# A change to a kernel

A Trainium2 kernel in raw Bass. Each change is traced through the code before it is run; then its result is given, and at the end why.

## The inputs

From the reference program:

~~~python
kernel_name = 'mk_xattn_ffn_d2_seqx_r8_51dac0'
~~~

The reference program's inputs, by name, type and shape:

~~~text
x: float32 [128, 64, 128]
ctx_1024: float32 [128, 64, 128]
L0_xattn_Wq: float32 [128, 128]
L0_xattn_bq: float32 [128]
L0_xattn_Wk: float32 [128, 128]
L0_xattn_bk: float32 [128]
L0_xattn_Wv: float32 [128, 128]
L0_xattn_bv: float32 [128]
L0_xattn_Wo: float32 [128, 128]
L0_xattn_bo: float32 [128]
L0_xattn_Wg: float32 [128, 1]
L0_xattn_ln_q_g: float32 [128]
L0_xattn_ln_q_b: float32 [128]
L0_xattn_ln_kv_g: float32 [128]
L0_xattn_ln_kv_b: float32 [128]
L0_xattn_ln_o_g: float32 [128]
L0_xattn_ln_o_b: float32 [128]
L0_ffn_w1_w: float32 [512, 128]
L0_ffn_w1_s: float32 [512]
L0_ffn_w2_w: float32 [512, 128]
L0_ffn_w2_s: float32 [512]
L0_ffn_h1_w: float32 [512, 512]
L0_ffn_h1_s: float32 [512]
L0_ffn_h2_w: float32 [512, 512]
L0_ffn_h2_s: float32 [512]
L0_ffn_w3_w: float32 [128, 512]
L0_ffn_w3_s: float32 [128]
L1_xattn_w_q: float32 [128, 128]
L1_xattn_b_q: float32 [128]
L1_xattn_w_k: float32 [128, 128]
L1_xattn_b_k: float32 [128]
L1_xattn_w_v: float32 [128, 128]
L1_xattn_b_v: float32 [128]
L1_xattn_w_o: float32 [128, 128]
L1_xattn_b_o: float32 [128]
L1_ffn_W1: float32 [128, 512]
L1_ffn_b1: float32 [512]
L1_ffn_W2: float32 [512, 128]
L1_ffn_b2: float32 [128]
~~~

## The kernel

This version passes the check below. Parts that the changes do not touch are left out, as marked.

~~~python
from contextlib import ExitStack
import concourse.bass as bass
from concourse import mybir
ALU = mybir.AluOpType
ACT = mybir.ActivationFunctionType
AX = mybir.AxisListType
F32 = mybir.dt.float32
F32R = mybir.dt.float32r
P = 128
EPS = 1e-5
HEADS = 16
HEAD_DIM = 8
# ... lines 13 to 18 stand in the diff
        return
    eng.wait_ge(sem, count)
def span(i, width):
    return slice(i * width, (i + 1) * width) if isinstance(i, int) else bass.ds(i * width, width)
class Steps:
    def __init__(self, total, lead, lag, unroll):
        self.total, self.first, self.last, self.unroll = total, -lead, total + lag, unroll
        self.lo = -(-lag // unroll) * unroll
        self.hi = (total - lead) // unroll * unroll
    def run(self, eng, step):
        for j in range(self.first, self.lo):
            step(j, j % self.unroll)
        with eng.Fori(self.lo, self.hi, self.unroll) as base:
            for u in range(self.unroll):
                step(base + u, u)
        for j in range(self.hi, self.last):
            step(j, j % self.unroll)
    def on(self, i):
        return not isinstance(i, int) or 0 <= i < self.total
def column(a):
    return a.rearrange("(p a) -> p a", a=1)
def row_everywhere(a):
    return a.rearrange("(a n) -> a n", a=1).to_broadcast([P, P])
def prepare(nc, t, a):
    with ExitStack() as ctx:
        def sb(name, shape, dt=F32):
            return ctx.enter_context(nc.sbuf_tensor(name, shape, dt))
        def sem(name):
            return ctx.enter_context(nc.semaphore(name))
# ... lines 48 to 53 left out
        rows = sb("rows", [P, 3, P])
        sums = sb("sums", [P, 4])
        vb = sb("vb", [P, 2])
        vb_wide = sb("vb_wide", [P, 2, P])
        ps = ctx.enter_context(nc.psum_tensor("prep_ps", [P, 4, 512], F32))
        ps_b = ctx.enter_context(nc.psum_tensor("prep_ps_b", [P, 512], F32))
        ps_r = ctx.enter_context(nc.psum_tensor("prep_ps_r", [P, 2, 512], F32))
        ld_small, ld_l, ld_x, ld_c = sem("ld_small"), sem("ld_l"), sem("ld_x"), sem("ld_c")
# ... lines 62 to 67 stand in the diff
        bias_ps, bias_row_ps = sem("bias_ps"), sem("bias_row_ps")
        vb_ready = sem("vb_ready")
        chain = sem("prep_chain")
# ... lines 71 to 73 left out
        GROUPS = [("w1", 0), ("w2", 0)] + [("h1", c) for c in range(4)] + [("h2", c) for c in range(4)] + [("w3", 0)]
        with nc.Block() as block:
            @block.sync
            def _(sp):
# ... lines 78 to 83 left out
                xv = a["x"].rearrange("(t b) s d -> (b s) t d", b=PER_TILE)
                cv = a["ctx_1024"].rearrange("(t b) s d -> (b s) t d", b=PER_TILE)
                xs = t.x[:, :].rearrange("p (t d) -> p t d", d=P)
                cs = t.ctx[:, :].rearrange("p (t d) -> p t d", d=P)
# ... lines 88 to 93 left out
            def _(act):
# ... lines 95 to 98 left out
                act.dma_start(rows[:, 0, :], row_everywhere(a["L0_xattn_Wg"].rearrange("d a -> (d a)"))).then_inc(ld_small, 16)
                act.dma_start(rows[:, 1, :], row_everywhere(a["L0_xattn_ln_q_g"])).then_inc(ld_small, 16)
                act.dma_start(rows[:, 2, :], row_everywhere(a["L0_xattn_ln_q_b"])).then_inc(ld_small, 16)
                act.dma_start(t.bias_row[:, 0, :], row_everywhere(a["L0_xattn_bo"])).then_inc(ld_small, 16)
                act.dma_start(t.bias_row[:, 1, :], row_everywhere(a["L1_xattn_b_o"])).then_inc(ld_small, 16)
# ... lines 104 to 112 left out
                for g in range(11):
                    act.wait_ge(turned, g + 1)
                    act.activation(t.w_hi[:, g, :], ps[:, g % 4, :], ACT.Copy).then_inc(hi_taken, 1)
                act.wait_ge(turned, 12)
                for n in (0, 1, 3):
                    act.activation(t.wa[:, 1, n, :], ps[:, 3, n * P:(n + 1) * P], ACT.Copy)
                act.activation(t.wa[:, 1, 2, :].rearrange("p (q c d) -> p q c d", q=2, d=HEAD_DIM),
                               ps[:, 3, 2 * P:3 * P].rearrange("p (c q d) -> p q c d", q=2, d=HEAD_DIM), ACT.Copy).then_inc(l1_taken, 1)
                act.wait_ge(ld_w, 32)
                act.activation(t.f1_hi[:, 0, :], raw_w1[:, :, :], ACT.Copy)
                act.activation(t.f1_hi[:, 1, :], raw_w2[:, :, :], ACT.Copy).then_inc(hi_taken, 1)
            @block.gpsimd
            def _(pool):
# ... lines 126 to 130 left out
                                       .rearrange("(r p) i -> p r i", p=P)).then_inc(ld_raw[s], 16)
                pool.dma_start(raw[:, 10, :, :], a["L0_ffn_w3_w"].rearrange("p (c i) -> p c i", i=P)).then_inc(ld_raw[4], 16)
                pool.dma_start(raw_w1[:, :, :], a["L1_ffn_W1"].rearrange("p (o i) -> p o i", i=P)).then_inc(ld_w, 16)
# ... lines 134 to 143 stand in the diff
                                        base=0, pattern=[[-HEAD_DIM, HEADS]], channel_multiplier=1).then_inc(consts_ready, 1)
                pool.wait_ge(consts_ready, 1)
                nc.gpsimd.affine_select(out=t.head_mask[:, :], in_=t.head_mask[:, :], compare_op=ALU.is_ge, fill=0.0,
                                        base=HEAD_DIM - 1, pattern=[[HEAD_DIM, HEADS]], channel_multiplier=-1).then_inc(consts_ready, 1)
            @block.tensor
            def _(pe):
# ... lines 150 to 155 left out
                for g in range(11):
# ... lines 157 to 161 left out
                    for r in range(4):
                        last = nc.tensor.transpose(ps[:, g % 4, r * P:(r + 1) * P], raw[:, g, r, :], t.ident[:, :])
# ... lines 164 to 166 left out
                for r in range(4):
                    last = nc.tensor.transpose(ps[:, 3, r * P:(r + 1) * P], raw_l1[:, r, :], t.ident[:, :])
                last.then_inc(turned, 1)
                pe.wait_ge(vb_ready, 1)
                nc.tensor.matmul(ps_r[:, 0, 0:P], vb_wide[:, 0, :], raw_l0[:, 3, :], start=True, stop=True)
                pe.wait_ge(l1_taken, 1)
                nc.tensor.matmul(ps_r[:, 1, 0:P], vb_wide[:, 1, :], t.wa[:, 1, 3, :], start=True, stop=True).then_inc(bias_row_ps, 1)
# ... lines 174 to 184 stand in the diff
                nc.vector.tensor_scalar(t.wa[:, 0, 1, :], raw_l0[:, 1, :], cols[:, 5:6], None, ALU.mult)
                by_half = "p (q c d) -> p q c d", "p (c q d) -> p q c d"
                nc.vector.tensor_scalar(t.wa[:, 0, 2, :].rearrange(by_half[0], q=2, d=HEAD_DIM),
                                        raw_l0[:, 2, :].rearrange(by_half[1], q=2, d=HEAD_DIM), cols[:, 5:6], None, ALU.mult)
                nc.vector.tensor_copy(t.wa[:, 0, 3, :], raw_l0[:, 3, :])
                nc.vector.tensor_tensor(t.gate_w[:, :], rows[:, 0, :], rows[:, 1, :], ALU.mult)
                nc.vector.tensor_tensor_reduce(out=vb_wide[:, 0, :], in0=rows[:, 0, :], in1=rows[:, 2, :], scale=1.0, scalar=0.0,
                                               op0=ALU.mult, op1=ALU.add, accum_out=sums[:, 0:1]).then_inc(chain, 1)
                dve.wait_ge(chain, 1)
                nc.vector.tensor_scalar(t.gate_nb[:, :], sums[:, 0:1], -1.0, None, ALU.mult)
                dve.wait_ge(bias_ps, 1)
                nc.vector.tensor_tensor(sums[:, 1:2], ps_b[:, 0:1], cols[:, 0:1], ALU.add)
                nc.vector.tensor_tensor(t.qk_bias[:, 0, 1:2], ps_b[:, 1:2], cols[:, 1:2], ALU.add)
                nc.vector.tensor_tensor(vb[:, 0:1], ps_b[:, 2:3], cols[:, 2:3], ALU.add)
                nc.vector.tensor_copy(vb[:, 1:2], cols[:, 9:10])
                nc.vector.tensor_scalar(t.qk_bias[:, 1, 0:1], cols[:, 7:8], s, None, ALU.mult)
                nc.vector.tensor_copy(t.qk_bias[:, 1, 1:2], cols[:, 8:9]).then_inc(chain, 1)
                dve.wait_ge(chain, 2)
                nc.vector.tensor_scalar(t.qk_bias[:, 0, 0:1], sums[:, 1:2], s, None, ALU.mult)
                nc.vector.tensor_copy(vb_wide[:, :, :], vb[:, :].unsqueeze(2).to_broadcast([P, 2, P])).then_inc(vb_ready, 1)
                for g in range(11):
                    dve.wait_ge(hi_taken, g + 1)
                    nc.vector.tensor_tensor(t.w_lo[:, g, :], ps[:, g % 4, :], t.w_hi[:, g, :].bitcast(F32), ALU.subtract).then_inc(lo_taken, 1)
                dve.wait_ge(hi_taken, 12)
                nc.vector.tensor_tensor(t.f1_lo[:, 0, :], raw_w1[:, :, :].rearrange("p o i -> p (o i)"),
                                        t.f1_hi[:, 0, :].bitcast(F32), ALU.subtract)
                nc.vector.tensor_tensor(t.f1_lo[:, 1, :], raw_w2[:, :, :].rearrange("p o i -> p (o i)"),
                                        t.f1_hi[:, 1, :].bitcast(F32), ALU.subtract)
                dve.wait_ge(bias_row_ps, 1)
                nc.vector.tensor_tensor(t.bias_row[:, 0, :], t.bias_row[:, 0, :], ps_r[:, 0, 0:P], ALU.add)
                nc.vector.tensor_tensor(t.bias_row[:, 1, :], t.bias_row[:, 1, :], ps_r[:, 1, 0:P], ALU.add)
                nc.vector.tensor_scalar(t.wa[:, 1, 0, :], t.wa[:, 1, 0, :], s, None, ALU.mult)
# ... lines 217 to 223 stand in the diff
        def sb(name, shape, dt=F32):
            return ctx.enter_context(nc.sbuf_tensor(f"{name}{layer}", shape, dt))
        def psum(name, n=1):
            return ctx.enter_context(nc.psum_tensor(f"{name}{layer}", [P, 512 * n], F32))
        def sem(name):
# ... lines 229 to 236 stand in the diff
        k_t = sb("k_t", [P, UNROLL, P])
        k_heads = sb("k_heads", [P, 2, HEADS, P])
# ... lines 239 to 245 stand in the diff
            gate_exp = sb("gate_exp", [P, UNROLL])
            gate = sb("gate", [P, UNROLL])
            gate_prod = sb("gate_prod", [P, P])
            y = sb("y", [P, 2, P])
# ... lines 250 to 257 stand in the diff
        ps_pt = psum("ps_pt", 2)
        ps_in = psum("ps_in")
        ps_qkv = psum("ps_qkv")
        ps_o = psum("ps_o")
        ps_y = psum("ps_y")
# ... lines 263 to 270 stand in the diff
        k_taken = sem("k_taken")
        qkv_taken = sem("qkv_taken")
        k_heads_ready = sem("k_heads_ready")
        scores_done = sem("scores_done")
        top_ready = sem("top_ready")
        shifted = sem("shifted")
        exp_done = sem("exp_done")
# ... lines 278 to 297 stand in the diff
                def step(j, u):
                    if on(j):
                        wait(pe, qkv_taken, j + 1)
                        wait(pe, k_heads_ready, j + 1)
                        wait(pe, shifted, j)
                        for half in range(2):
                            for b in range(PER_TILE):
                                last = nc.tensor.matmul(
                                    ps_s[b * SEQ:(b + 1) * SEQ, half * 512:(half + 1) * 512],
                                    q_t[:, u, b * SEQ:(b + 1) * SEQ],
# ... lines 308 to 322 stand in the diff
                        wait(pe, prob_t_taken, i)
                        for hp in range(PAIRS):
                            last = nc.tensor.transpose(ps_pt[:, hp * P:(hp + 1) * P],
                                                       prob[:, s % 2, hp * P:(hp + 1) * P], t.ident[:, :])
                        last.then_inc(prob_t_done, 1)
                    i, s = j + 2, (u + 2) % UNROLL
                    if on(i):
                        wait(pe, in_t_taken, i + 1)
                        wait(pe, qkv_taken, i)
                        nc.tensor.matmul(ps_qkv[:, P:2 * P], wk, turned[:, s % 2, 1, :], start=True, stop=True)
                        nc.tensor.matmul(ps_qkv[:, 0:P], wq, turned[:, s % 2, 0, :], start=True, stop=True)
                        for b in range(PER_TILE):
                            for h2 in range(2):
                                last = nc.tensor.matmul(
                                    ps_qkv[h2 * SEQ:(h2 + 1) * SEQ, 2 * P + b * SEQ:2 * P + (b + 1) * SEQ],
# ... lines 338 to 381 stand in the diff
                        wait(act, pv_done, i - 1)
                        nc.scalar.activation(prob_t[:, s % 2, :, :], ps_pt[:, :].rearrange("p (n d) -> p n d", n=PAIRS),
                                             ACT.Copy).then_inc(prob_t_taken, 1)
                    i, s = j + 2, (u + 2) % UNROLL
                    if on(i):
                        wait(act, qkv_done, i + 1)
                        wait(act, k_heads_ready, i - 3)
                        nc.scalar.activation(k_t[:, s, :], ps_qkv[:, P:2 * P], ACT.Identity,
                                             bias=t.qk_bias[:, layer, 1:2]).then_inc(k_taken, 1)
                        wait(act, scores_done, i - 3)
                        nc.scalar.activation(q_t[:, s, :], ps_qkv[:, 0:P], ACT.Identity,
                                             bias=t.qk_bias[:, layer, 0:1], scale=1.0)
# ... lines 394 to 411 stand in the diff
                def step(j, u):
                    i, s = j + 1, (u + 1) % UNROLL
                    if on(i):
                        wait(pool, k_taken, i + 1)
                        wait(pool, scores_done, i - 1)
                        nc.gpsimd.tensor_tensor(k_heads[:, s % 2, :, :],
                                                k_t[:, s, :].unsqueeze(1).to_broadcast([P, HEADS, P]),
# ... lines 419 to 436 stand in the diff
                steps.run(pool, step)
# ... lines 438 to 457 stand in the diff
                                                       scale=1.0, scalar=0.0, op0=ALU.mult, op1=ALU.add,
# ... lines 459 to 473 stand in the diff
                        nc.vector.tensor_tensor(prob[:, u % 2, :].rearrange("p (h k) -> p h k", h=HEADS),
# ... lines 475 to 528 stand in the diff
    nc.tensor.matmul(out, w_hi, x_lo, start=False, stop=False)
    return nc.tensor.matmul(out, w_hi, x_hi, start=False, stop=last)
CHUNK_TILES = 4
CHUNK = CHUNK_TILES * P
def feed_forward(nc, t, layer):
    three = layer == 0
    N = t.tiles // CHUNK_TILES
    steps = Steps(N, lead=2, lag=2, unroll=1)
    on = steps.on
    with ExitStack() as ctx:
        def sb(name, shape, dt=F32):
            return ctx.enter_context(nc.sbuf_tensor(f"f{name}{layer}", shape, dt))
        def psum(name, n=1):
            return ctx.enter_context(nc.psum_tensor(f"f{name}{layer}", [P, 512 * n], F32))
        def sem(name):
            return ctx.enter_context(nc.semaphore(f"f{name}{layer}"))
        stats = sb("stats", [P, CHUNK_TILES, 6])
        moments = sb("moments", [P, CHUNK_TILES, 2])
        spread = sb("spread", [P, CHUNK_TILES])
        rstd = sb("rstd", [P, CHUNK_TILES])
        normed = sb("normed", [P, CHUNK_TILES, P])
# ... lines 550 to 555 left out
        out_t = sb("out_t", [P, CHUNK])
        ps = psum("ps", 6)
        ps_in = psum("ps_in")
        ps_out = psum("ps_out")
        stats_chain = sem("stats_chain")
        spread_ready = sem("spread_ready")
        rstd_ready = sem("rstd_ready")
        norm_ready = sem("norm_ready")
        in_t_done = sem("in_t_done")
# ... lines 565 to 574 left out
        x_done = sem("x_done")
# ... lines 576 to 582 left out
        with nc.Block() as block:
            @block.tensor
            def _(pe):
                def turn_in(i):
                    if on(i):
                        wait(pe, norm_ready, i + 1)
                        wait(pe, x_lo_ready, i)
                        for k in range(CHUNK_TILES):
                            last = nc.tensor.transpose(ps_in[:, k * P:(k + 1) * P], normed[:, k, :], t.ident[:, :])
                        last.then_inc(in_t_done, 1)
# ... lines 593 to 630 left out
                def down(i):
# ... lines 632 to 634 left out
                    wait(pe, x_done, i)
# ... lines 636 to 661 left out
            def _(act):
                def hidden(i, level, func, scale=None, bias=None):
                    for o in range(4):
# ... lines 665 to 673 left out
                        nc.scalar.activation(h[:, o % 2, :], bank(o), func,
                                             scale=scale[:, o:o + 1] if scale is not None else 1.0,
                                             bias=bias[:, o:o + 1] if bias is not None else 0.0).then_inc(act_ready[level], 1)
                        split_hi(i, level, o)
                def split_hi(i, level, o):
                    wait(act, act_ready[level], 4 * i + o + 1)
                    wait(act, *readers(i, level))
                    nc.scalar.activation(h_hi[level][:, o, :], h[:, o % 2, :], ACT.Copy).then_inc(hi_ready[level], 1)
# ... lines 682 to 685 left out
                def take_in(i):
                    if on(i):
                        wait(act, in_t_done, i + 1)
                        wait(act, done[0], 4 * i)
                        nc.scalar.activation(x_hi[:, :], ps_in[:, :], ACT.Copy).then_inc(x_hi_ready, 1)
                def take_out(i):
                    if on(i):
                        wait(act, out_done, i + 1)
                        wait(act, back_done, i)
                        if three:
                            nc.scalar.activation(out_t[:, :], ps_out[:, :], ACT.Copy, scale=t.s3[:, 0:1]).then_inc(out_taken, 1)
                        else:
                            nc.scalar.activation(out_t[:, :], ps_out[:, :], ACT.Identity, bias=t.b2[:, 0:1]).then_inc(out_taken, 1)
                def silu_stage(i):
                    if not on(i):
                        return
                    for o in range(4):
                        wait(act, done[0], 4 * i + o + 1)
                        wait(act, act_ready[0], 4 * i + o - 1)
                        nc.scalar.activation(silu[:, o % 2, :], bank(2 * (o % 3)), ACT.Silu,
                                             scale=t.s[:, 0, o:o + 1]).then_inc(silu_ready, 1)
# ... lines 707 to 724 left out
            def _(pool):
                def step(j, u):
                    if on(j + 2):
                        wait(pool, spread_ready, j + 3)
                        wait(pool, norm_ready, j + 2)
                        nc.gpsimd.tensor_tensor(rstd[:, :], spread[:, :], t.minus_half[:, 0:CHUNK_TILES], ALU.pow).then_inc(rstd_ready, 1)
                steps.run(pool, step)
            @block.vector
            def _(dve):
                def split_lo(i, level, o):
                    wait(dve, hi_ready[level], 4 * i + o + 1)
                    nc.vector.tensor_tensor(h_lo[level][:, o, :], h[:, o % 2, :], h_hi[level][:, o, :].bitcast(F32),
                                            ALU.subtract).then_inc(lo_ready[level], 1)
# ... lines 738 to 742 left out
                def moments_of(i):
# ... lines 744 to 747 left out
                    wait(dve, rstd_ready, i)
                    nc.vector.tensor_scalar(spread[:, :], moments[:, :, 1], EPS, None, ALU.add).then_inc(spread_ready, 1)
                def normalise(i):
                    if not on(i):
                        return
                    wait(dve, rstd_ready, i + 1)
                    wait(dve, in_t_done, i)
                    for k in range(CHUNK_TILES):
                        last = nc.vector.tensor_scalar(normed[:, k, :], t.x[:, span(i * CHUNK_TILES + k, P)], moments[:, k, 0:1],
                                                       rstd[:, k:k + 1], ALU.subtract, ALU.mult)
                    last.then_inc(norm_ready, 1)
                def split_in(i):
                    if on(i):
                        wait(dve, x_hi_ready, i + 1)
                        wait(dve, done[0], 4 * i)
                        nc.vector.tensor_tensor(x_lo[:, :], ps_in[:, :], x_hi[:, :].bitcast(F32), ALU.subtract).then_inc(x_lo_ready, 1)
                def product_stage(i):
                    if not on(i):
                        return
                    for o in range(4):
                        wait(dve, silu_ready, 4 * i + o + 1)
                        wait(dve, *((lo_ready[0], 4 * i + o - 1) if o > 1 else (lo_ready[1], 4 * i)))
                        nc.vector.scalar_tensor_tensor(out=h[:, o % 2, :], in0=bank(2 * (o % 3) + 1), scalar=t.s[:, 1, o:o + 1],
                                                       in1=silu[:, o % 2, :], op0=ALU.mult, op1=ALU.mult).then_inc(act_ready[0], 1)
# ... lines 772 to 774 left out
                def residual(i):
                    if on(i):
                        wait(dve, back_done, i + 1)
                        nc.vector.tensor_tensor(t.x[:, span(i, CHUNK)], ps_out[:, :], t.x[:, span(i, CHUNK)], ALU.add).then_inc(x_done, 1)
# ... lines 779 to 802 left out
                steps.run(dve, step)
            @block.sync
            def _(sp):
# ... lines 806 to 808 left out
                with sp.Fori(0, N) as i:
                    wait(sp, x_done, i + 1)
                    sp.dma_start(t.out.rearrange("(t b) s d -> (b s) t d", b=PER_TILE)[:, bass.ds(i * CHUNK_TILES, CHUNK_TILES), :],
# ... lines 812 to 815 left out
def two_layer_xattn_ffn(nc, a, out):
    with ExitStack() as ctx:
        def sb(name, shape, dt=F32):
            return ctx.enter_context(nc.sbuf_tensor(name, shape, dt))
        t = Tensors()
        t.out = out
        t.tiles = a["x"].shape[0] // PER_TILE
        t.x = sb("x_res", [P, t.tiles * P])
# ... lines 824 to 832 stand in the diff
        t.ln_o_g = sb("ln_o_g", [P, P])
        t.ln_o_b = sb("ln_o_b", [P, P])
        t.gate_w = sb("gate_w", [P, P])
        t.gate_nb = sb("gate_nb", [P, 1])
# ... lines 837 to 864 left out
~~~

## The check

Each version is built for the chip and then run in the instruction-level simulator with its race detector on. The run must end, and the outputs must be finite and agree with the reference within bounds. A version can fail by a data race, a semaphore race, a deadlock, NaN or inf, wrong values, a read of memory that it has not written, or a refusal by the build. The simulator fills memory that was never written with NaN and refuses most reads of bytes that still belong to an earlier tile.

## Change 1, to the kernel above

~~~diff
--- before.py
+++ after.py
@@ -13,6 +13,7 @@
 SEQ = 64
 PER_TILE = P // SEQ
 PAIRS = HEADS // 2
+PAIR_COLS = 32
 UNROLL = 4
 def wait(eng, sem, count):
     if isinstance(count, int) and count <= 0:
@@ -62,6 +63,7 @@
         ld_raw = [sem(f"ld_raw{g}") for g in range(5)]
         ld_w = sem("ld_w")
         ident_zero, ident_ready, consts_ready = sem("ident_zero"), sem("ident_ready"), sem("consts_ready")
+        v_zero = sem("v_zero")
         turned = sem("turned")
         hi_taken, lo_taken = sem("hi_taken"), sem("lo_taken")
         l1_taken = sem("l1_taken")
@@ -134,10 +136,9 @@
                 pool.dma_start(raw_w2[:, :, :], a["L1_ffn_W2"].rearrange("(c p) o -> p c o", p=P)).then_inc(ld_w, 16)
                 nc.gpsimd.memset(t.ident[:, :], 0.0).then_inc(ident_zero, 1)
                 nc.gpsimd.memset(t.head_mask[:, :], 1.0).then_inc(ident_zero, 1)
-                nc.gpsimd.memset(t.ones_of_pair[:, :, :], 0.0).then_inc(ident_zero, 1)
                 nc.gpsimd.memset(t.minus_half[:, :], -0.5)
-                nc.gpsimd.memset(t.v_by_pair[:, :, :, :], 0.0)
-                pool.wait_ge(ident_zero, 3)
+                nc.gpsimd.memset(t.v_by_pair[:, :, :, :], 0.0).then_inc(v_zero, 1)
+                pool.wait_ge(ident_zero, 2)
                 nc.gpsimd.affine_select(out=t.ident[:, :], in_=t.ident[:, :], compare_op=ALU.not_equal, fill=1.0,
                                         base=0, pattern=[[-1, P]], channel_multiplier=1).then_inc(ident_ready, 1)
                 nc.gpsimd.affine_select(out=t.head_mask[:, :], in_=t.head_mask[:, :], compare_op=ALU.is_ge, fill=0.0,
@@ -174,11 +175,10 @@
             @block.vector
             def _(dve):
                 s = float(HEAD_DIM) ** -0.5
-                dve.wait_ge(ident_zero, 3)
-                for parity in range(2):
-                    for h2 in range(2):
-                        c0 = parity * 16 + h2 * HEAD_DIM
-                        nc.vector.memset(t.ones_of_pair[h2 * SEQ:(h2 + 1) * SEQ, parity, c0:c0 + HEAD_DIM], 1.0)
+                dve.wait_ge(v_zero, 1)
+                for h2 in range(2):
+                    c0 = 2 * HEAD_DIM + h2
+                    nc.vector.memset(t.v_by_pair[h2 * SEQ:(h2 + 1) * SEQ, :, :, c0:c0 + 1], 1.0)
                 dve.wait_ge(ld_l, 128)
                 dve.wait_ge(ld_small, 16 * 24)
                 nc.vector.tensor_scalar(t.wa[:, 0, 0, :], raw_l0[:, 0, :], cols[:, 3:4], s, ALU.mult, ALU.mult)
@@ -217,7 +217,7 @@
 def attention(nc, t, layer):
     gated = layer == 0
     T = t.tiles
-    steps = Steps(T, lead=5, lag=5, unroll=UNROLL)
+    steps = Steps(T, lead=5, lag=7, unroll=UNROLL)
     on = steps.on
     wq, wk, wv, wo = (t.wa[:, layer, n, :] for n in range(4))
     with ExitStack() as ctx:
@@ -229,8 +229,9 @@
             return ctx.enter_context(nc.semaphore(f"{name}{layer}"))
         stats = sb("stats", [P, UNROLL, 2, 6])
         moments = sb("moments", [P, UNROLL, 2, 2])
-        spread = sb("spread", [P, UNROLL, 2])
-        rstd = sb("rstd", [P, UNROLL, 2])
+        spread = sb("spread", [P, UNROLL, 3])
+        rstd = sb("rstd", [P, UNROLL, 3])
+        offset = sb("offset", [P, UNROLL, 2])
         normed = sb("normed", [P, UNROLL, 2, P])
         turned = sb("turned", [P, 2, 2, P])
         q_t = sb("q_t", [P, UNROLL, P])
@@ -239,7 +240,9 @@
         top = sb("top", [P, 2, HEADS])
         prob = sb("prob", [P, 2, HEADS * SEQ])
         prob_t = sb("prob_t", [P, 2, PAIRS, P])
-        rden = sb("rden", [P, P])
+        sums_t = sb("sums_t", [P, 2, 2, P])
+        rden = sb("rden", [P, 2, PAIRS, 2])
+        heads_out = sb("heads_out", [P, 2, P])
         out_t = sb("out_t", [P, 2, P])
         if gated:
             gate_in = sb("gate_in", [P, UNROLL])
@@ -250,8 +253,6 @@
             y_stats = sb("y_stats", [P, 6])
             y_moments = sb("y_moments", [P, UNROLL, 2])
             y_tmp = sb("y_tmp", [P, UNROLL])
-            y_spread = sb("y_spread", [P, UNROLL])
-            y_rstd = sb("y_rstd", [P, UNROLL])
             y_scale = sb("y_scale", [P, 1])
             y_gain = sb("y_gain", [P, P])
         ps_s = psum("ps_s", 2)
@@ -263,8 +264,8 @@
         ln_chain = sem("ln_chain")
         spread_ready = sem("spread_ready")
         rstd_ready = sem("rstd_ready")
+        offset_ready = sem("offset_ready")
         norm_ready = sem("norm_ready")
-        ctx_ready = sem("ctx_ready")
         in_t_done = sem("in_t_done")
         in_t_taken = sem("in_t_taken")
         qkv_done = sem("qkv_done")
@@ -278,20 +279,27 @@
         prob_t_done = sem("prob_t_done")
         prob_t_taken = sem("prob_t_taken")
         pv_done = sem("pv_done")
+        sums_taken = sem("sums_taken")
+        sums_back = sem("sums_back")
         rden_ready = sem("rden_ready")
+        heads_ready = sem("heads_ready")
+        heads_t_done = sem("heads_t_done")
         out_t_ready = sem("out_t_ready")
         y_done = sem("y_done")
         y_taken = sem("y_taken")
         biased = sem("biased")
-        z_prod = sem("z_prod")
         z_ready = sem("z_ready")
         gate_exp_ready = sem("gate_exp_ready")
         y_chain = sem("y_chain")
         y_spread_ready = sem("y_spread_ready")
-        y_rstd_ready = sem("y_rstd_ready")
         y2_chain = sem("y2_chain")
         x_done = sem("x_done")
         closing_row = t.ln_o_b[:, :] if gated else t.bias_row[:, 1, :]
+        NORMS = 2 if gated else 1
+        def upto(count):
+            return min(count, T) if isinstance(count, int) else count
+        def rstd_step(j):
+            return j + 6
         with nc.Block() as block:
             @block.tensor
             def _(pe):
@@ -308,15 +316,28 @@
                                     k_heads[:, u % 2, half * 8:(half + 1) * 8, b * SEQ:(b + 1) * SEQ],
                                     start=True, stop=True)
                         last.then_inc(scores_done, 1)
+                    i, s = j - 2, (u - 2) % UNROLL
+                    if on(i):
+                        wait(pe, sums_taken, i + 1)
+                        wait(pe, heads_ready, i)
+                        wait(pe, in_t_taken, upto(j + 3))
+                        for half in range(2):
+                            last = nc.tensor.transpose(ps_in[:, (2 + half) * P:(3 + half) * P], sums_t[:, s % 2, half, :], t.ident[:, :])
+                        last.then_inc(sums_back, 1)
                     i, s = j + 3, (u + 3) % UNROLL
                     if on(i):
                         wait(pe, norm_ready, i + 1)
-                        if not gated:
-                            wait(pe, ctx_ready, i + 1)
                         wait(pe, in_t_taken, i)
+                        wait(pe, heads_ready, j - 2)
                         for n in range(2):
                             last = nc.tensor.transpose(ps_in[:, n * P:(n + 1) * P], normed[:, s, n, :], t.ident[:, :])
                         last.then_inc(in_t_done, 1)
+                    i, s = j - 3, (u - 3) % UNROLL
+                    if on(i):
+                        wait(pe, heads_ready, i + 1)
+                        wait(pe, out_t_ready, i)
+                        wait(pe, sums_taken, upto(j - 1))
+                        nc.tensor.transpose(ps_o[:, 2 * P:3 * P], heads_out[:, s % 2, :], t.ident[:, :]).then_inc(heads_t_done, 1)
                     i, s = j - 1, (u - 1) % UNROLL
                     if on(i):
                         wait(pe, exp_done, i + 1)
@@ -338,44 +359,40 @@
                                     turned[:, s % 2, 1, b * SEQ:(b + 1) * SEQ],
                                     wv[:, h2 * SEQ:(h2 + 1) * SEQ], start=True, stop=True)
                         last.then_inc(qkv_done, 1)
-                    i, s = j - 1, (u - 1) % UNROLL
-                    if on(i):
-                        wait(pe, prob_t_taken, i + 1)
-                        wait(pe, out_t_ready, i)
-                        for b in range(PER_TILE):
-                            for parity in range(2):
-                                for c in range(4):
-                                    hp = 2 * c + parity
-                                    nc.tensor.matmul(ps_o[32 * c:32 * c + 32, b * SEQ:(b + 1) * SEQ],
-                                                     t.v_by_pair[:, s, 4 * b + c, parity * 32:parity * 32 + 32],
-                                                     prob_t[:, s % 2, hp, b * SEQ:(b + 1) * SEQ],
-                                                     start=(parity == 0), stop=(parity == 1))
-                        for parity in range(2):
-                            for c in range(4):
-                                last = nc.tensor.matmul(ps_o[32 * c:32 * c + 32, P:2 * P],
-                                                        t.ones_of_pair[:, parity, :],
-                                                        prob_t[:, s % 2, 2 * c + parity, :],
-                                                        start=(parity == 0), stop=(parity == 1))
-                        last.then_inc(pv_done, 1)
-                    i, s = j - 2, (u - 2) % UNROLL
+                    i, s = j - 4, u
                     if on(i):
                         wait(pe, out_t_ready, i + 1)
                         wait(pe, y_taken, i)
                         nc.tensor.matmul(ps_y[:, 0:P], out_t[:, s % 2, :], wo, start=True, stop=True).then_inc(y_done, 1)
+                    i, s = j - 1, (u - 1) % UNROLL
+                    if on(i):
+                        wait(pe, prob_t_taken, i + 1)
+                        wait(pe, sums_taken, i)
+                        wait(pe, out_t_ready, j - 2)
+                        for b in range(PER_TILE):
+                            for half in range(2):
+                                for c in range(4):
+                                    hp = 4 * half + c
+                                    last = nc.tensor.matmul(
+                                        ps_o[PAIR_COLS * c:PAIR_COLS * (c + 1), half * P + b * SEQ:half * P + (b + 1) * SEQ],
+                                        t.v_by_pair[:, s, b * PAIRS + hp, :],
+                                        prob_t[:, s % 2, hp, b * SEQ:(b + 1) * SEQ], start=True, stop=True)
+                        last.then_inc(pv_done, 1)
                 steps.run(pe, step)
             @block.scalar
             def _(act):
                 def step(j, u):
-                    if not gated and on(j + 4):
-                        i, s = j + 4, u
-                        wait(act, in_t_done, i - 3)
-                        nc.scalar.activation(normed[:, s, 1, :], t.ctx[:, span(i, P)], ACT.Copy).then_inc(ctx_ready, 1)
                     i, s = j + 3, (u + 3) % UNROLL
                     if on(i):
                         wait(act, in_t_done, i + 1)
                         wait(act, qkv_done, i - 1)
                         nc.scalar.activation(turned[:, s % 2, :, :], ps_in[:, 0:2 * P].rearrange("p (n d) -> p n d", n=2),
                                              ACT.Copy).then_inc(in_t_taken, 1)
+                    i, s = j - 3, (u - 3) % UNROLL
+                    if on(i):
+                        wait(act, heads_t_done, i + 1)
+                        wait(act, y_done, i - 1)
+                        nc.scalar.activation(out_t[:, s % 2, :], ps_o[:, 2 * P:3 * P], ACT.Copy).then_inc(out_t_ready, 1)
                     i, s = j - 1, (u - 1) % UNROLL
                     if on(i):
                         wait(act, prob_t_done, i + 1)
@@ -394,18 +411,38 @@
                         wait(act, pv_done, i - 3)
                         for h2 in range(2):
                             rows = slice(h2 * SEQ, (h2 + 1) * SEQ)
-                            src = ps_qkv[rows, 2 * P:3 * P].rearrange("p (c r d) -> p c r d", r=2, d=HEAD_DIM)
-                            dst = t.v_by_pair[rows, s, :, :].rearrange("p c (r q) -> p c r q", r=2)
-                            last = nc.scalar.activation(dst[:, :, :, h2 * HEAD_DIM:(h2 + 1) * HEAD_DIM], src, ACT.Copy)
+                            last = nc.scalar.activation(
+                                t.v_by_pair[rows, s, :, h2 * HEAD_DIM:(h2 + 1) * HEAD_DIM],
+                                ps_qkv[rows, 2 * P:3 * P].rearrange("p (m d) -> p m d", d=HEAD_DIM), ACT.Copy)
                         last.then_inc(qkv_taken, 1)
+                    i, s = j + 4, u
+                    if on(i):
+                        wait(act, offset_ready, i + 1)
+                        wait(act, in_t_done, i - 3)
+                        if gated:
+                            wait(act, z_ready, i - 3)
+                        src = (t.x[:, span(i, P)], t.ctx[:, span(i, P)])
+                        for k in range(NORMS):
+                            last = nc.scalar.activation(normed[:, s, k, :], src[k], ACT.Identity,
+                                                        scale=rstd[:, s, k:k + 1], bias=offset[:, s, k:k + 1])
+                        if not gated:
+                            last = nc.scalar.activation(normed[:, s, 1, :], src[1], ACT.Copy)
+                        last.then_inc(norm_ready, 1)
                     if on(j):
                         wait(act, shifted, j + 1)
                         nc.scalar.activation(prob[:, u % 2, :], prob[:, u % 2, :], ACT.Exp).then_inc(exp_done, 1)
-                        if gated:
-                            wait(act, z_ready, j + 1)
-                            wait(act, y_spread_ready, j - 3)
-                            nc.scalar.activation(gate_exp[:, u:u + 1], gate_in[:, u:u + 1], ACT.Exp, scale=-1.0,
-                                                 bias=t.gate_nb[:, 0:1]).then_inc(gate_exp_ready, 1)
+                    i, s = j - 3, (u - 3) % UNROLL
+                    if gated and on(i):
+                        wait(act, z_ready, i + 1)
+                        wait(act, y_chain, 5 * (i - 4) + 2)
+                        nc.scalar.activation(gate_exp[:, s:s + 1], gate_in[:, s:s + 1], ACT.Exp, scale=-1.0,
+                                             bias=t.gate_nb[:, 0:1]).then_inc(gate_exp_ready, 1)
+                    i, s = j - 1, (u - 1) % UNROLL
+                    if on(i):
+                        wait(act, pv_done, i + 1)
+                        wait(act, sums_back, i - 1)
+                        nc.scalar.activation(sums_t[:, s % 2, :, :], ps_o[:, 0:2 * P].rearrange("p (n d) -> p n d", n=2),
+                                             ACT.Copy).then_inc(sums_taken, 1)
                 steps.run(act, step)
             @block.gpsimd
             def _(pool):
@@ -419,18 +456,18 @@
                                                 t.head_mask[:, :].unsqueeze(2).to_broadcast([P, HEADS, P]),
                                                 ALU.mult).then_inc(k_heads_ready, 1)
                     i, s = j + 5, (u + 5) % UNROLL
+                    first, last = NORMS, 0
                     if on(i):
                         wait(pool, spread_ready, i + 1)
                         wait(pool, norm_ready, i - 3)
-                        n = 2 if gated else 1
-                        nc.gpsimd.tensor_tensor(rstd[:, s, 0:n], spread[:, s, 0:n], t.minus_half[:, 0:n],
+                        first, last = 0, NORMS
+                    if gated and on(j - 5):
+                        wait(pool, y_spread_ready, j - 4)
+                        wait(pool, x_done, j - 8)
+                        last = 3
+                    if last:
+                        nc.gpsimd.tensor_tensor(rstd[:, s, first:last], spread[:, s, first:last], t.minus_half[:, first:last],
                                                 ALU.pow).then_inc(rstd_ready, 1)
-                    i, s = j - 3, (u - 3) % UNROLL
-                    if gated and on(i):
-                        wait(pool, y_spread_ready, i + 1)
-                        wait(pool, x_done, i - 3)
-                        nc.gpsimd.tensor_tensor(y_rstd[:, s:s + 1], y_spread[:, s:s + 1], t.minus_half[:, 0:1],
-                                                ALU.pow).then_inc(y_rstd_ready, 1)
                     if on(j):
                         wait(pool, norm_ready, j + 1)
                         nc.gpsimd.tensor_tensor(t.x[:, span(j, P)], t.x[:, span(j, P)], closing_row, ALU.add).then_inc(biased, 1)
@@ -438,20 +475,12 @@
             @block.vector
             def _(dve):
                 def step(j, u):
-                    i, s = j - 2, (u - 2) % UNROLL
-                    if on(i):
-                        wait(dve, pv_done, i + 1)
-                        wait(dve, y_done, i - 1)
-                        nc.vector.reciprocal(rden[:, :], ps_o[:, P:2 * P]).then_inc(rden_ready, 1)
-                        wait(dve, rden_ready, i + 1)
-                        nc.vector.tensor_tensor(out_t[:, s % 2, :], ps_o[:, 0:P], rden[:, :], ALU.mult).then_inc(out_t_ready, 1)
-                    i, s = j + 5, (u + 5) % UNROLL
-                    if on(i):
-                        n = 2 if gated else 1
-                        src = (t.x[:, span(i, P)], t.ctx[:, span(i, P)])
-                        for k in range(n):
-                            last = nc.vector.bn_stats(stats[:, s, k, :], src[k])
-                        last.then_inc(ln_chain, 1)
+                    i, s = j + 4, u
+                    if on(i):
+                        wait(dve, rstd_ready, rstd_step(j - 1))
+                        wait(dve, norm_ready, i - 3)
+                        nc.vector.scalar_tensor_tensor(out=offset[:, s, 0:NORMS], in0=moments[:, s, 0:NORMS, 0], scalar=-1.0,
+                                                       in1=rstd[:, s, 0:NORMS], op0=ALU.mult, op1=ALU.mult).then_inc(offset_ready, 1)
                     if gated and on(j):
                         wait(dve, gate_exp_ready, j - 3)
                         nc.vector.tensor_tensor_reduce(out=gate_prod[:, :], in0=normed[:, u, 0, :], in1=t.gate_w[:, :],
@@ -459,15 +488,44 @@
                                                        accum_out=gate_in[:, u:u + 1]).then_inc(z_ready, 1)
                     i, s = j + 5, (u + 5) % UNROLL
                     if on(i):
-                        wait(dve, ln_chain, 2 * i + 1)
+                        src = (t.x[:, span(i, P)], t.ctx[:, span(i, P)])
+                        for k in range(NORMS):
+                            last = nc.vector.bn_stats(stats[:, s, k, :], src[k])
+                        last.then_inc(ln_chain, 1)
+                    if on(j + 5):
+                        wait(dve, ln_chain, 2 * (j + 5) + 1)
+                    i, s = j - 3, (u - 3) % UNROLL
+                    sums = ps_in[:, 2 * P:4 * P].rearrange("p (m r) -> p m r", r=PAIR_COLS)
+                    if on(i):
+                        wait(dve, sums_back, i + 1)
+                        wait(dve, in_t_taken, upto(j + 3))
+                        nc.vector.reciprocal(rden[:, s % 2, :, :], sums[:, :, 2 * HEAD_DIM:2 * HEAD_DIM + 2]).then_inc(rden_ready, 1)
+                    i, s = j + 5, (u + 5) % UNROLL
+                    if on(i):
+                        for k in range(NORMS):
+                            last = nc.vector.bn_aggr(moments[:, s, k, :], stats[:, s, k, :])
+                        last.then_inc(ln_chain, 1)
+                    i, s = j - 3, (u - 3) % UNROLL
+                    if on(i):
+                        wait(dve, rden_ready, i + 1)
+                        wait(dve, heads_t_done, i - 1)
+                        nc.vector.tensor_tensor(heads_out[:, s % 2, :].rearrange("p (m h d) -> p m h d", h=2, d=HEAD_DIM),
+                                                sums[:, :, 0:2 * HEAD_DIM].rearrange("p m (h d) -> p m h d", d=HEAD_DIM),
+                                                rden[:, s % 2, :, :].unsqueeze(3).to_broadcast([P, PAIRS, 2, HEAD_DIM]),
+                                                ALU.mult).then_inc(heads_ready, 1)
+                    i, s = j + 5, (u + 5) % UNROLL
+                    if on(i):
+                        wait(dve, ln_chain, 2 * i + 2)
+                        wait(dve, rstd_ready, rstd_step(j - 4))
+                        if gated:
+                            nc.vector.tensor_scalar(spread[:, s, 0:1], moments[:, s, 0, 1:2], 1.0 + EPS, EPS * EPS, ALU.mult, ALU.add)
+                            nc.vector.tensor_scalar(spread[:, s, 1:2], moments[:, s, 1, 1:2], EPS, None, ALU.add).then_inc(spread_ready, 1)
+                        else:
+                            nc.vector.tensor_scalar(spread[:, s, 0:1], moments[:, s, 0, 1:2], EPS, None, ALU.add).then_inc(spread_ready, 1)
                     if on(j):
                         wait(dve, scores_done, j + 1)
                         nc.vector.tensor_reduce(out=top[:, u % 2, :], in_=ps_s[:, :].rearrange("p (h k) -> p h k", h=HEADS),
                                                 op=ALU.max, axis=AX.X).then_inc(top_ready, 1)
-                    if on(i):
-                        for k in range(2 if gated else 1):
-                            last = nc.vector.bn_aggr(moments[:, s, k, :], stats[:, s, k, :])
-                        last.then_inc(ln_chain, 1)
                     if on(j):
                         wait(dve, top_ready, j + 1)
                         wait(dve, prob_t_done, j - 1)
@@ -475,54 +533,41 @@
                                                 ps_s[:, :].rearrange("p (h k) -> p h k", h=HEADS),
                                                 top[:, u % 2, :].unsqueeze(2).to_broadcast([P, HEADS, SEQ]),
                                                 ALU.subtract).then_inc(shifted, 1)
-                    if on(i):
-                        wait(dve, ln_chain, 2 * i + 2)
-                        wait(dve, rstd_ready, i - 3)
-                        if gated:
-                            nc.vector.tensor_scalar(spread[:, s, 0:1], moments[:, s, 0, 1:2], 1.0 + EPS, EPS * EPS, ALU.mult, ALU.add)
-                            nc.vector.tensor_scalar(spread[:, s, 1:2], moments[:, s, 1, 1:2], EPS, None, ALU.add).then_inc(spread_ready, 1)
-                        else:
-                            nc.vector.tensor_scalar(spread[:, s, 0:1], moments[:, s, 0, 1:2], EPS, None, ALU.add).then_inc(spread_ready, 1)
-                    i, s = j + 4, u
-                    if on(i):
-                        wait(dve, rstd_ready, i + 1)
-                        wait(dve, in_t_done, i - 3)
-                        src = (t.x[:, span(i, P)], t.ctx[:, span(i, P)])
-                        for k in range(2 if gated else 1):
-                            last = nc.vector.tensor_scalar(normed[:, s, k, :], src[k], moments[:, s, k, 0:1],
-                                                           rstd[:, s, k:k + 1], ALU.subtract, ALU.mult)
-                        last.then_inc(norm_ready, 1)
-                    i, s = j - 4, u
-                    if gated and on(i):
-                        wait(dve, y_rstd_ready, i + 1)
-                        wait(dve, biased, i + 1)
-                        nc.vector.tensor_tensor(y_scale[:, 0:1], y_rstd[:, s:s + 1], gate[:, s:s + 1], ALU.mult)
-                        nc.vector.scalar_tensor_tensor(out=y_gain[:, :], in0=y[:, s % 2, :], scalar=y_moments[:, s, 0:1],
+                    a, sa = j - 6, (u - 6) % UNROLL
+                    b, s = j - 5, (u - 5) % UNROLL
+                    if gated and on(b):
+                        wait(dve, y_done, b + 1)
+                        nc.vector.tensor_tensor(y[:, s % 2, :], ps_y[:, 0:P], t.bias_row[:, 0, :], ALU.add).then_inc(y_taken, 1)
+                        wait(dve, gate_exp_ready, b + 1)
+                        nc.vector.tensor_scalar(gate[:, s:s + 1], gate_exp[:, s:s + 1], 1.0, None, ALU.add).then_inc(y_chain, 1)
+                    if gated and on(a):
+                        wait(dve, rstd_ready, rstd_step(j - 1))
+                        wait(dve, biased, a + 1)
+                        nc.vector.tensor_tensor(y_scale[:, 0:1], rstd[:, (sa + 2) % UNROLL, 2:3], gate[:, sa:sa + 1], ALU.mult)
+                        nc.vector.scalar_tensor_tensor(out=y_gain[:, :], in0=y[:, sa % 2, :], scalar=y_moments[:, sa, 0:1],
                                                        in1=t.ln_o_g[:, :], op0=ALU.subtract, op1=ALU.mult).then_inc(y2_chain, 1)
-                        wait(dve, y2_chain, i + 1)
-                        nc.vector.scalar_tensor_tensor(out=t.x[:, span(i, P)], in0=y_gain[:, :], scalar=y_scale[:, 0:1],
-                                                       in1=t.x[:, span(i, P)], op0=ALU.mult, op1=ALU.add).then_inc(x_done, 1)
-                    i, s = j - 3, (u - 3) % UNROLL
-                    if gated and on(i):
-                        wait(dve, y_done, i + 1)
-                        nc.vector.tensor_tensor(y[:, s % 2, :], ps_y[:, 0:P], t.bias_row[:, 0, :], ALU.add).then_inc(y_taken, 1)
-                        wait(dve, gate_exp_ready, i + 1)
-                        nc.vector.tensor_scalar(gate[:, s:s + 1], gate_exp[:, s:s + 1], 1.0, None, ALU.add).then_inc(y_chain, 1)
-                        wait(dve, y_taken, i + 1)
+                    if gated and on(b):
+                        wait(dve, y_taken, b + 1)
                         nc.vector.bn_stats(y_stats[:, :], y[:, s % 2, :]).then_inc(y_chain, 1)
-                        wait(dve, y_chain, 5 * i + 2)
+                        wait(dve, y_chain, 5 * b + 2)
                         nc.vector.reciprocal(gate[:, s:s + 1], gate[:, s:s + 1]).then_inc(y_chain, 1)
                         nc.vector.bn_aggr(y_moments[:, s, :], y_stats[:, :]).then_inc(y_chain, 1)
-                        wait(dve, y_chain, 5 * i + 4)
+                    if gated and on(a):
+                        wait(dve, y2_chain, a + 1)
+                        nc.vector.scalar_tensor_tensor(out=t.x[:, span(a, P)], in0=y_gain[:, :], scalar=y_scale[:, 0:1],
+                                                       in1=t.x[:, span(a, P)], op0=ALU.mult, op1=ALU.add).then_inc(x_done, 1)
+                    if gated and on(b):
+                        wait(dve, y_chain, 5 * b + 4)
                         nc.vector.tensor_scalar(y_tmp[:, s:s + 1], y_moments[:, s, 1:2], gate[:, s:s + 1], gate[:, s:s + 1],
                                                 ALU.mult, ALU.mult).then_inc(y_chain, 1)
-                        wait(dve, y_chain, 5 * i + 5)
-                        wait(dve, y_rstd_ready, i - 3)
-                        nc.vector.tensor_scalar(y_spread[:, s:s + 1], y_tmp[:, s:s + 1], EPS, None, ALU.add).then_inc(y_spread_ready, 1)
-                    if not gated and on(i):
-                        wait(dve, y_done, i + 1)
-                        wait(dve, biased, i + 1)
-                        nc.vector.tensor_tensor(t.x[:, span(i, P)], ps_y[:, 0:P], t.x[:, span(i, P)], ALU.add).then_inc(y_taken, 1)
+                        wait(dve, y_chain, 5 * b + 5)
+                        wait(dve, rstd_ready, rstd_step(j - 4))
+                        nc.vector.tensor_scalar(spread[:, (s + 2) % UNROLL, 2:3], y_tmp[:, s:s + 1], EPS, None,
+                                                ALU.add).then_inc(y_spread_ready, 1)
+                    if not gated and on(b):
+                        wait(dve, y_done, b + 1)
+                        wait(dve, biased, b + 1)
+                        nc.vector.tensor_tensor(t.x[:, span(b, P)], ps_y[:, 0:P], t.x[:, span(b, P)], ALU.add).then_inc(y_taken, 1)
                 steps.run(dve, step)
 def split_products(nc, out, w_hi, w_lo, x_hi, x_lo, first, last):
     nc.tensor.matmul(out, w_lo, x_hi, start=first, stop=False)
@@ -824,9 +869,8 @@
         t.ctx = sb("ctx_res", [P, t.tiles * P])
         t.ident = sb("ident", [P, P])
         t.head_mask = sb("head_mask", [P, HEADS])
-        t.ones_of_pair = sb("ones_of_pair", [P, 2, 32])
         t.minus_half = sb("minus_half", [P, 4])
-        t.v_by_pair = sb("v_by_pair", [P, UNROLL, PER_TILE * PAIRS // 2, 96])
+        t.v_by_pair = sb("v_by_pair", [P, UNROLL, PER_TILE * PAIRS, PAIR_COLS])
         t.wa = sb("wa", [P, 2, 4, P])
         t.qk_bias = sb("qk_bias", [P, 2, 2])
         t.bias_row = sb("bias_row", [P, 2, P])
~~~

### Trace

1. The diff in order.
 - `PAIR_COLS = 32`; new semaphore `v_zero`. The prep memsets lose `ones_of_pair`, and `ident_zero` is awaited at 2. DVE sets ones inside `v_by_pair`.
 - Attention takes lag 7. `spread`/`rstd` gain a third column. `offset`, `sums_t` and `heads_out` are new, `rden` is reshaped, and `y_spread`/`y_rstd` go.
 - New semaphores: `offset_ready`, `sums_taken`, `sums_back`, `heads_ready`, `heads_t_done`. Gone: `ctx_ready`, `z_prod`, `y_rstd_ready`.
 - PE: PV goes into `ps_o` 0:2P, sums are transposed into `ps_in` 2P:4P, heads into `ps_o` 2P:3P, and y moves to j-4.
 - ACT: normalisation, `out_t` and `sums_t` copies, later `gate_exp`.
 - Pool: one merged pow. DVE: offsets, division, and y work at lags 5 and 6.
 - `v_by_pair` becomes [P,4,16,32].

2. Prep. Do two `ident_zero` increments cover what the selects need? The two remaining are the `ident` and `head_mask` memsets, the two buffers selected on. DVE waits `v_zero` 1, raised by the zeroing memset itself, before writing column 16+h2 on rows h2*64 to h2*64+63. Later ACT writes touch columns 0:16 only, so ones and zeros persist into layer 1. `v_by_pair` shrinks from 12288 to 8192 bytes, while `sums_t` and `heads_out` add 3072, so space is no worry.

3. Values. For pair hp=4*half+c, the matmul puts head parity h2 in rows 32c+8*h2+d and its exp sum in row 32c+16+h2. ACT's V source is `"p (m d)"` with m=b*8+hp, matching `b * PAIRS + hp`. After transposing each half, column half*128+32c+r regroups as m=hp, r. `sums[:, :, 16:18]` has shape [128,8,2], the shape of `rden`. The product in (m h d) order is natural head order, and `wo` is `raw_l0[:, 3, :]` in natural order. The old layout, 32c+16*parity+8*h2, was the same order. All 128 rows and 256 columns of the `ps_o` part are written, so nothing unwritten is copied.

4. Legality. The DVE multiply has one PSUM input (`sums`) and one SBUF input (`rden`), within the one-PSUM-input limit in the Trainium skill's PSUM page. Its operands have three free dims. Every PV matmul is alone with `start=True, stop=True`, so cleared written-bits lose no partial sum. The Identity activation takes [P,1] scale and bias: x*rstd - mean*rstd, the same normalisation.

5. Merged pow count. Pool increments `rstd_ready` once at each step from j=-5 (then j+6=1). In layer 0, `on(j+5)` ends at T-6 and `on(j-5)` runs 5 to T+4, so the run is unbroken for the Fori sizes used (lo is 8). DVE's `rstd_step(j - 1)` at tile i=j+4 is j+5=i+1; at a=j-6 it needs pool step j-1, which has `on(j-6)`, total T+10 at the end. Layer 1 ends at T, and its last offset wait, j=T-5, is T. The counts fit.

6. Slots of the third column. At step j DVE writes slot ((u-5)+2)%4=(u+1)%4; Pool uses (u+5)%4, the same. DVE at a=j-6 reads ((u-6)+2)%4=u, the slot of pool step j-1. Reuse: Pool waits `x_done` j-8, meaning tile j-9, the previous user; columns 0:2 are guarded by `norm_ready` i-3. DVE's rewrite of `spread` waits `rstd_step(j - 4)`. With `on(i)` false the slice is 2:3; before j=5 it is 0:2, so column 2 is not read unwritten.

7. `ps_in`, one bank, with PE, ACT and DVE on it. Take j=10. PE writes sums of tile 8 after `heads_ready` 8 (DVE finished tile 7) and `in_t_taken` 13 (ACT finished tile 12). It then writes the inputs of tile 13; ACT reads them on `in_t_done` 14. DVE at j=11 reads tile 8 only after `in_t_taken` 14, so ACT's read is over. PE's next write, at j=11, waits `heads_ready` 9. At the tail `upto` caps the count at T, while input transposes stop at j=T-4. Every pair is ordered.

8. `ps_o`, one bank. At j=10 heads of tile 7 wait `sums_taken` 9 (tile 8 copied) and `out_t_ready` 7. PV of tile 9 waits `sums_taken` 9 and `out_t_ready` 8, so ACT's copy of tile 7 is over. ACT's copies wait `heads_t_done` and `pv_done`. No PE write overlaps an ACT read.

9. Does DVE read `normed` before ACT writes it? The gate product at j reads tile j, and the offset block waits `norm_ready` i-3=j+1. For j above T-5 that block is off. At j=T-4, DVE already holds `scores_done` T-4 from step T-5; PE had by then transposed tile T-3 behind `norm_ready`. The order is carried that way. ACT's rewrite of the slot waits `in_t_done` and, gated, `z_ready` i-3.

10. Two-slot buffers. `sums_t` waits `sums_back` i-1, `heads_out` waits `heads_t_done` i-1, `out_t` waits `y_done` i-1; each frees tile i-2. `offset` waits `norm_ready` i-3. `y` for b uses the slot of b-2, read in the preceding step before its `y2_chain` wait. `gate_exp` waits `y_chain` 5(i-4)+2, past the gate add of tile i-4; only DVE increments that semaphore. Final x writes follow `biased`, which follows `norm_ready`, so ACT's reads of x precede them.

11. Is there a cycle? At step j, PE's sums and heads need DVE's division of tile j-3 from step j. That division needs `sums_back` from PE j-1, `in_t_taken` from ACT j-1, `gate_exp` from ACT j-1 and rstd from pool j-1. It precedes DVE's `scores_done` wait. ACT's `out_t` needs PE heads of j, and PV needs that `out_t`. PE's y needs DVE's y take in j, which needs scores of j and `y_done` of PE j-1. ACT's normalise needs DVE's offset and z, both early in j. Pool's pow needs DVE's end of j, and its result is used at j+1. All edges point back or earlier.

12. First and last trips: sums begin at j=2, division at j=3, with `in_t_taken` 6 from PE step 2. The last update is at j=T+5, inside lag 7. In Fori, j from 8 makes a at least 2, and j+5 stays below T.

13. No fault was found. The riskiest access is DVE's read of sums in the shared `ps_in` bank, closed by `wait(dve, in_t_taken, upto(j + 3))` and PE's `heads_ready` waits. The forecast is a pass, with residual doubt over the many rephased waits.

Verdict before the run: it passes the check (chance of passing: 87 in 100).

### Result

The version passed the check.

## Why change 1 passed

A near version failed with a data race:

~~~text
PsumBankConflict: PSUM bank conflict (core 0): PE WRITE(ps_o0) and the earlier Activation READ(ps_o0) both use PSUM bank 6, partitions 0-31, and nothing orders them: the earlier instruction is Activation instruction #806 and engine PE is only synchronized with Activation instructions through #805.
Prior Instruction I-2171 : ACT Activation wait:S[y_done0]>=61 out=[dt.float32@out_t0_set:[[256, 128], [1, 128]]] in=[dt.float32@ps_o0_set+256:[[512, 128], [1, 128]], 0, 1, 0] func=ActivationFunctionType.Copy  update:S[out_t_ready0]++1
[cut]
~~~

From that version to this one:

~~~diff
--- before.py
+++ after.py
@@ -336,4 +336,5 @@
                     if on(i):
                         wait(pe, heads_ready, i + 1)
+                        wait(pe, out_t_ready, i)
                         wait(pe, sums_taken, upto(j - 1))
                         nc.tensor.transpose(ps_o[:, 2 * P:3 * P], heads_out[:, s % 2, :], t.ident[:, :]).then_inc(heads_t_done, 1)
~~~

The place that breaks most easily is bank `ps_o` at the end of the loop, where PE transposes heads into `ps_o[:, 2 * P:3 * P]` while ACT may still be copying the previous tile's heads from the same columns.

While PV runs, its own `wait(pe, out_t_ready, j - 2)` already covers this: PV at step j proves tile j-3 copied, and the next step's transpose is of tile j-2. PV ends at j=T, proving only tile T-3. At j=T+2 the transpose of tile T-1 needs tile T-2 copied. Step T+1's y matmul proved only tile T-3, and step T+2's y matmul, which proves T-2, comes after the transpose. `sums_taken`, capped at T, is raised at ACT step T, before the copy of T-2 at ACT step T+1.

The added `wait(pe, out_t_ready, i)`, with i=T-1, supplies that order. The near version lacks it. Its message names the ACT copy waiting `y_done0` at 61, so tile 62; PE knows ACT only through #805, not #806. The PE instruction is cut; likely it is the transpose of tile 63, the last if T=64.

The deciding rule, from the message and the Trainium skill's PSUM page, is that two engines' accesses to one bank and quadrant must be ordered. A chip run of either version: not run.

The trace in hindsight. The forecast was right. Step 8 decided it: it lists `out_t_ready` 7 before the heads of tile 7, the wait the near version lacks. It ran only j=10, where the previous step's PV (i=8, `out_t_ready` 7) already gives that order, so it did not show why the line is needed at j=T+2. Step 13 put the riskiest access in `ps_in`, while the near version's fault was in `ps_o`.

One false step: step 12, "`in_t_taken` 6 from PE step 2". ACT raises that count, at its step 2, for tile 5. The conclusion is unaffected.

The pass settles step 13's doubt over the rephased waits for the simulator's run.

To carry over. When several engines share a PSUM bank in a software pipeline, test each cross-engine order again in the trailing steps, where a block whose wait supplied that order has already stopped.
